# Four-layer residual GNN stack in one hand-synchronised kernel: one-hot scatter matmuls, indirect row gathers, PSUM rounds shared by PE, Vector and Scalar

A Trainium2 kernel in raw Bass, reviewed for correctness before it was run.

## The reference

~~~python
import numpy as np
import jax
import jax.numpy as jnp
def _softmax(x, axis=-1):
    return jax.nn.softmax(x, axis=axis)
def _gelu(x):
    return jax.nn.gelu(x, approximate=True)
def _silu(x):
    return jax.nn.silu(x)
def _sigmoid(x):
    return jax.nn.sigmoid(x)
def _layernorm(x, axis=-1, eps=1e-05):
    m = jnp.mean(x, axis=axis, keepdims=True)
    v = jnp.var(x, axis=axis, keepdims=True)
    return (x - m) / jnp.sqrt(v + eps)
def _scatter_add(tgt, idx, src, axis=0):
    return tgt.at[idx].add(src)
def _segment_sum(src, seg, n):
    return jax.ops.segment_sum(src, seg, n)
kernel_name = 'mk_gnn_resnorm_d4_gnn_r32_76701a'
def setup_inputs(seed: int=0):
    np.random.seed(seed)
    _w = jnp.asarray
    def _rec_inputs():
        import jax
        import jax.numpy as jnp
        _gk = jax.random.key(seed)
        x = -0.0003713 + 1 * jax.random.normal(jax.random.fold_in(_gk, 1), (3125, 128), jnp.float32)
        src = jax.random.randint(jax.random.fold_in(_gk, 2), (100000,), 0, 3125, jnp.int32)
        dst = jax.random.randint(jax.random.fold_in(_gk, 3), (100000,), 0, 3125, jnp.int32)
        _o = jnp.argsort(dst, stable=True)
        src = src[_o]
        dst = dst[_o]
        edge_weight = jax.random.uniform(jax.random.fold_in(_gk, 13), (100000,), jnp.float32, 0.0, 1)
        return (x, src, dst, edge_weight)
    x, src, dst, edge_weight = _rec_inputs()
    def _L0_gnn_setup():
        import jax, jax.numpy as jnp
        import numpy as np
        N = 3125
        E = 100000
        D_IN = 128
        D_OUT = 128
        key = jax.random.key(seed)
        k1, k2, k3, k4, k5, k6 = jax.random.split(key, 6)
        x = jax.random.normal(k1, (N, D_IN), dtype=jnp.float32)
        edge_row = jax.random.randint(k2, (E,), 0, N)
        edge_col = jax.random.randint(k3, (E,), 0, N)
        edge_val = jax.random.uniform(k4, (E,), dtype=jnp.float32)
        stdv = 1.0 / np.sqrt(D_OUT)
        weight = jax.random.uniform(k5, (D_IN, D_OUT), dtype=jnp.float32, minval=-stdv, maxval=stdv)
        bias = jax.random.uniform(k6, (D_OUT,), dtype=jnp.float32, minval=-stdv, maxval=stdv)
        return {'x': x, 'edge_row': edge_row, 'edge_col': edge_col, 'edge_val': edge_val, 'weight': weight, 'bias': bias}
    _L0_gnn_all = _L0_gnn_setup()
    _L0_gnn_in = {k: v for k, v in _L0_gnn_all.items() if k in ('weight', 'bias')}
    del _L0_gnn_all
    def _L1_gnn_setup():
        import jax, jax.numpy as jnp
        import numpy as np
        N_NODES = 3125
        N_EDGES = 18750
        DIM = 128
        key = jax.random.key(seed)
        k = jax.random.split(key, 6)
        h = jax.random.normal(k[0], (N_NODES, DIM), dtype=jnp.float32)
        edge_index = jax.random.randint(k[1], (2, N_EDGES), 0, N_NODES, dtype=jnp.int64)
        s = 1.0 / np.sqrt(DIM)
        W_self = jax.random.normal(k[2], (DIM, DIM), dtype=jnp.float32) * s
        b_self = jax.random.normal(k[3], (DIM,), dtype=jnp.float32) * s
        W_nei = jax.random.normal(k[4], (DIM, DIM), dtype=jnp.float32) * s
        b_nei = jax.random.normal(k[5], (DIM,), dtype=jnp.float32) * s
        return {'h': h, 'edge_index': edge_index, 'W_self': W_self, 'b_self': b_self, 'W_nei': W_nei, 'b_nei': b_nei}
    _L1_gnn_all = _L1_gnn_setup()
    _L1_gnn_in = {k: v for k, v in _L1_gnn_all.items() if k in ('W_self', 'b_self', 'W_nei', 'b_nei')}
    del _L1_gnn_all
    def _L2_gnn_setup():
        import jax, jax.numpy as jnp
        import numpy as np
        N_NODES = 50000
        N_EDGES = 25000
        D_IN = 128
        D_EMB = 128
        D_HID = 2 * D_EMB
        key = jax.random.key(seed)
        ks = jax.random.split(key, 9)
        x = jax.random.normal(ks[0], (N_NODES, D_IN), dtype=jnp.float32)
        edge_index = jax.random.randint(ks[1], (2, N_EDGES), 0, N_NODES, dtype=jnp.int32)
        s = 1.0 / np.sqrt(D_IN)
        W_l = jax.random.uniform(ks[2], (D_IN, D_HID), jnp.float32, -s, s)
        b_l = jax.random.uniform(ks[3], (D_HID,), jnp.float32, -s, s)
        W_r = jax.random.uniform(ks[4], (D_IN, D_HID), jnp.float32, -s, s)
        sh = 1.0 / np.sqrt(D_HID)
        Wm1 = jax.random.uniform(ks[5], (D_HID, D_HID), jnp.float32, -sh, sh)
        bm1 = jax.random.uniform(ks[6], (D_HID,), jnp.float32, -sh, sh)
        Wm2 = jax.random.uniform(ks[7], (D_HID, D_EMB), jnp.float32, -sh, sh)
        bm2 = jax.random.uniform(ks[8], (D_EMB,), jnp.float32, -sh, sh)
        return {'x': x, 'edge_index': edge_index, 'W_l': W_l, 'b_l': b_l, 'W_r': W_r, 'Wm1': Wm1, 'bm1': bm1, 'Wm2': Wm2, 'bm2': bm2}
    _L2_gnn_all = _L2_gnn_setup()
    _L2_gnn_in = {k: v for k, v in _L2_gnn_all.items() if k in ('W_l', 'b_l', 'W_r', 'Wm1', 'bm1', 'Wm2', 'bm2')}
    del _L2_gnn_all
    def _L3_gnn_setup():
        import jax, jax.numpy as jnp
        import numpy as np
        ALPHA = 0.2
        LN_EPS = 1e-05
        N_NODES = 3125
        N_EDGES = 50000
        F_IN = 128
        F_OUT = 128
        key = jax.random.key(seed)
        k_x, k_e, k_w, k_a = jax.random.split(key, 4)
        x = jax.random.normal(k_x, (N_NODES, F_IN), dtype=jnp.float32)
        edge = jax.random.randint(k_e, (2, N_EDGES), 0, N_NODES, dtype=jnp.int64)
        std_w = 1.414 * np.sqrt(2.0 / (F_IN + F_OUT))
        W = jax.random.normal(k_w, (F_IN, F_OUT), dtype=jnp.float32) * std_w
        std_a = 1.414 * np.sqrt(2.0 / (1 + 2 * F_OUT))
        a = jax.random.normal(k_a, (2 * F_OUT,), dtype=jnp.float32) * std_a
        bias = jnp.zeros((F_OUT,), dtype=jnp.float32)
        gamma = jnp.ones((F_OUT,), dtype=jnp.float32)
        beta = jnp.zeros((F_OUT,), dtype=jnp.float32)
        return {'input': x, 'edge': edge, 'W': W, 'a': a, 'bias': bias, 'gamma': gamma, 'beta': beta}
    _L3_gnn_all = _L3_gnn_setup()
    _L3_gnn_in = {k: v for k, v in _L3_gnn_all.items() if k in ('W', 'a', 'bias', 'gamma', 'beta')}
    del _L3_gnn_all
    return {'x': x, 'src': src, 'dst': dst, 'edge_weight': edge_weight, 'L0_gnn_weight': _L0_gnn_in['weight'], 'L0_gnn_bias': _L0_gnn_in['bias'], 'L1_gnn_W_self': _L1_gnn_in['W_self'], 'L1_gnn_b_self': _L1_gnn_in['b_self'], 'L1_gnn_W_nei': _L1_gnn_in['W_nei'], 'L1_gnn_b_nei': _L1_gnn_in['b_nei'], 'L2_gnn_W_l': _L2_gnn_in['W_l'], 'L2_gnn_b_l': _L2_gnn_in['b_l'], 'L2_gnn_W_r': _L2_gnn_in['W_r'], 'L2_gnn_Wm1': _L2_gnn_in['Wm1'], 'L2_gnn_bm1': _L2_gnn_in['bm1'], 'L2_gnn_Wm2': _L2_gnn_in['Wm2'], 'L2_gnn_bm2': _L2_gnn_in['bm2'], 'L3_gnn_W': _L3_gnn_in['W'], 'L3_gnn_a': _L3_gnn_in['a'], 'L3_gnn_bias': _L3_gnn_in['bias'], 'L3_gnn_gamma': _L3_gnn_in['gamma'], 'L3_gnn_beta': _L3_gnn_in['beta']}
def reference(x, src, dst, edge_weight, L0_gnn_weight, L0_gnn_bias, L1_gnn_W_self, L1_gnn_b_self, L1_gnn_W_nei, L1_gnn_b_nei, L2_gnn_W_l, L2_gnn_b_l, L2_gnn_W_r, L2_gnn_Wm1, L2_gnn_bm1, L2_gnn_Wm2, L2_gnn_bm2, L3_gnn_W, L3_gnn_a, L3_gnn_bias, L3_gnn_gamma, L3_gnn_beta):
    import jax
    import jax.numpy as jnp
    def _L0_gnn_ref(x, edge_row, edge_col, edge_val, weight, bias):
        import jax, jax.numpy as jnp
        import numpy as np
        N = 3125
        E = 100000
        D_IN = 128
        D_OUT = 128
        support = x @ weight
        msgs = support[edge_col] * edge_val[:, None]
        out = jax.ops.segment_sum(msgs, edge_row, num_segments=N)
        return out + bias
    def _L1_gnn_ref(h, edge_index, W_self, b_self, W_nei, b_nei):
        import jax, jax.numpy as jnp
        import numpy as np
        N_NODES = 3125
        N_EDGES = 18750
        DIM = 128
        src, dst = (edge_index[0], edge_index[1])
        n = h.shape[0]
        msgs = h[src]
        agg = jax.ops.segment_sum(msgs, dst, num_segments=n)
        deg = jax.ops.segment_sum(jnp.ones_like(dst, dtype=h.dtype), dst, num_segments=n)
        deg = jnp.clip(deg, 1.0, None)[:, None]
        mean = agg / deg
        out = h @ W_self.T + b_self + mean @ W_nei.T + b_nei
        return jax.nn.relu(out)
    def _L2_gnn_ref(x, edge_index, W_l, b_l, W_r, Wm1, bm1, Wm2, bm2):
        import jax, jax.numpy as jnp
        import numpy as np
        N_NODES = 50000
        N_EDGES = 25000
        D_IN = 128
        D_EMB = 128
        D_HID = 2 * D_EMB
        n = x.shape[0]
        src, dst = (edge_index[0], edge_index[1])
        msg = x[src]
        agg_sum = jax.ops.segment_sum(msg, dst, num_segments=n)
        deg = jax.ops.segment_sum(jnp.ones((src.shape[0],), x.dtype), dst, num_segments=n)
        agg = agg_sum / jnp.maximum(deg, 1.0)[:, None]
        h = jax.nn.relu(agg @ W_l + x @ W_r + b_l)
        h = jax.nn.relu(h @ Wm1 + bm1)
        return h @ Wm2 + bm2
    def _L3_gnn_ref(input, edge, W, a, bias, gamma, beta):
        import jax, jax.numpy as jnp
        import numpy as np
        ALPHA = 0.2
        LN_EPS = 1e-05
        N_NODES = 3125
        N_EDGES = 50000
        F_IN = 128
        F_OUT = 128
        N = input.shape[0]
        F = W.shape[1]
        src, dst = (edge[0], edge[1])
        h = input @ W + bias
        s_src = h @ a[:F]
        s_dst = h @ a[F:]
        e = jax.nn.leaky_relu(s_src[src] + s_dst[dst], ALPHA)
        e = jnp.exp(e - jnp.max(e))
        rowsum = jax.ops.segment_sum(e, src, num_segments=N) + 1e-08
        h_prime = jax.ops.segment_sum(e[:, None] * h[dst], src, num_segments=N)
        h_prime = h_prime / rowsum[:, None]
        h_prime = h_prime + input
        mu = jnp.mean(h_prime, axis=-1, keepdims=True)
        var = jnp.var(h_prime, axis=-1, keepdims=True)
        h_norm = (h_prime - mu) / jnp.sqrt(var + LN_EPS) * gamma + beta
        return jax.nn.elu(h_norm)
    edge_index = jnp.stack([src, dst])
    x = _layernorm(x + _L0_gnn_ref(x, src, dst, edge_weight, L0_gnn_weight, L0_gnn_bias), axis=-1)
    x = _layernorm(x + _L1_gnn_ref(x, edge_index, L1_gnn_W_self, L1_gnn_b_self, L1_gnn_W_nei, L1_gnn_b_nei), axis=-1)
    x = _layernorm(x + _L2_gnn_ref(x, edge_index, L2_gnn_W_l, L2_gnn_b_l, L2_gnn_W_r, L2_gnn_Wm1, L2_gnn_bm1, L2_gnn_Wm2, L2_gnn_bm2), axis=-1)
    x = _layernorm(x + _L3_gnn_ref(x, edge_index, L3_gnn_W, L3_gnn_a, L3_gnn_bias, L3_gnn_gamma, L3_gnn_beta), axis=-1)
    return x
_drawn_inputs = setup_inputs
def setup_inputs(seed=0):
    import zlib
    import numpy as np
    out = dict(_drawn_inputs(seed))
    spreads = {'L3_gnn_bias': (0.0, 0.1), 'L3_gnn_gamma': (1.0, 0.2), 'L3_gnn_beta': (0.0, 0.1)}
    factors = {'L2_gnn_b_l': 6.994, 'L2_gnn_bm1': 3.501}
    for name, (base, spread) in spreads.items():
        noise = np.random.default_rng([zlib.crc32(name.encode()), seed]).standard_normal(out[name].shape)
        drawn = base * np.exp(spread * noise) if base else spread * noise
        out[name] = jnp.asarray(drawn.astype(out[name].dtype))
    for name, factor in factors.items():
        out[name] = (out[name] * factor).astype(out[name].dtype)
    return out
~~~

## The kernel

A first version; none has passed the check yet.

The kernel runs all four graph layers with their residual layer norms in a single program, keeping features transposed in SBUF and storing each layer's node table to DRAM for the next gather. Edges are taken in 800 chunks of 125. GpSimd gathers rows, the Vector engine builds a one-hot matrix and weighted messages, and the PE accumulates the segment sum over seven PSUM banks. Dense steps go through numbered fill and evacuate rounds over the same banks, so each wait value follows from the round's position. Attention uses a global maximum, a scatter of the row sums and a scatter of the weighted rows, with the bias folded in as `B3 * rowsum`.

~~~python
from contextlib import ExitStack
import concourse.bass as bass
from concourse import mybir
ALU = mybir.AluOpType
ACT = mybir.ActivationFunctionType
AX_X = mybir.AxisListType.X
F32 = mybir.dt.float32
I32 = mybir.dt.int32
RMAX = bass.bass_isa.ReduceOp.max
LN_EPS = 1e-5
ALPHA = 0.2
SUM_EPS = 1e-8
def gnn_stack(nc, x_in, src, dst, edge_weight, w0, b0, w_selfT, b_self, w_neiT, b_nei,
              w_l, b_l, w_r, wm1, bm1, wm2, bm2, w3, a3, b3, gamma, beta, out):
    N, D = x_in.shape
    E = src.shape[0]
    P = 125
    H = N // P
    EC = E // P
    QB = 4
    QW = QB * P
    GROUPS = [(q * QW, min(QW, N - q * QW)) for q in range(-(-N // QW))]
    NQ = len(GROUPS)
    BLOCKS = [list(range(q * QB, min(H, (q + 1) * QB))) for q in range(NQ)]
    assert H * P == N and EC * P == E and EC % 2 == 0 and D == 128
    HALVES = w_l.shape[1] // D
    with ExitStack() as ctx:
        def sb(name, shape, dt=F32):
            return ctx.enter_context(nc.sbuf_tensor(name, shape, dt))
        def sem(name):
            return ctx.enter_context(nc.semaphore(name))
        acc = ctx.enter_context(nc.psum_tensor("acc", [128, 8, 512], F32))
        x = sb("x", [P, H, D])
        xT = sb("xT", [128, N])
        aggT = sb("aggT", [128, N])
        normT = sb("normT", [128, N])
        yT = sb("yT", [128, N])
        hidden = sb("hidden", [128, HALVES, N])
        x3 = sb("x3", [P, H, D])
        hid2 = [aggT, yT]
        src_i = sb("src_i", [P, EC], I32)
        dst_i = sb("dst_i", [P, EC], I32)
        src_f = sb("src_f", [P, EC])
        dst_f = sb("dst_f", [P, EC])
        w_e = sb("w_e", [P, EC])
        ones_e = sb("ones_e", [P, EC])
        s_of = [sb("s_of_dst", [P, EC]), sb("s_of_src", [P, EC])]
        node_iota = sb("node_iota", [P, N])
        ident = sb("ident", [128, 128])
        ones = sb("ones", [128, 128])
        zeros = sb("zeros", [P, 512])
        eps = sb("eps", [128, 1])
        W0, WS, WN, W3 = sb("W0", [D, D]), sb("WS", [D, D]), sb("WN", [D, D]), sb("W3", [D, D])
        WL, WR = sb("WL", [D, HALVES * D]), sb("WR", [D, HALVES * D])
        WM1 = sb("WM1", [D, HALVES, HALVES * D])
        WM2 = sb("WM2", [D, HALVES, D])
        A3 = sb("A3", [D, 2])
        B0, BS, BN_, B3, G3, BE3, BM2 = (sb(n, [D, 1]) for n in ("B0", "BS", "BN", "B3", "G3", "BE3", "BM2"))
        BL, BM1 = sb("BL", [D, HALVES]), sb("BM1", [D, HALVES])
        gidx = [sb(f"gidx{s}", [P, 1], I32) for s in range(2)]
        rows = [sb(f"rows{s}", [P, D]) for s in range(2)]
        srow = [sb(f"srow{s}", [P, 2]) for s in range(2)]
        msg = [sb(f"msg{s}", [P, D]) for s in range(2)]
        onehot = [sb(f"onehot{s}", [P, N]) for s in range(2)]
        stats = sb("stats", [P, H, 6])
        mv = sb("mv", [P, H, 2])
        rstd = sb("rstd", [P, H])
        s_node = sb("s_node", [P, H, 2])
        z_e = sb("z_e", [P, EC])
        e_e = sb("e_e", [P, EC])
        pmax = sb("pmax", [P, 1])
        pause = sb("pause", [P, 1])
        gmax = sb("gmax", [P, 1])
        tmp = sb("tmp", [128, QW])
        tmp2 = sb("tmp2", [128, QW])
        tables = [x_in] + [nc.dram_tensor(f"x{n}_tab", [N, D], F32, kind="Internal").ap() for n in (1, 2, 3)]
        s_table = nc.dram_tensor("s_tab", [N, 2], F32, kind="Internal").ap()
        loaded = sem("loaded")
        consts_ready = sem("consts_ready")
        dve_chain = sem("dve_chain")
        edges_ready = sem("edges_ready")
        gidx_ready = sem("gidx_ready")
        gathered = [sem(f"gathered{s}") for s in range(2)]
        sgathered = [sem(f"sgathered{s}") for s in range(2)]
        scol_done = sem("scol_done")
        msg_ready = sem("msg_ready")
        chunk_done = sem("chunk_done")
        scatter_done = sem("scatter_done")
        agg_out = sem("agg_out")
        mm_done = sem("mm_done")
        ev_dve = sem("ev_dve")
        ev_act = sem("ev_act")
        var_ready = sem("var_ready")
        std_ready = sem("std_ready")
        elu_in = sem("elu_in")
        elu_exp = sem("elu_exp")
        x_new = sem("x_new")
        table_ready = sem("table_ready")
        s_tab_ready = sem("s_tab_ready")
        exp_in = sem("exp_in")
        exp_out = sem("exp_out")
        max_in = sem("max_in")
        max_out = sem("max_out")
        out_ready = sem("out_ready")
        out_stored = sem("out_stored")
        ROUNDS = [("fwd0", ev_dve),
                  ("lin0", ev_dve), ("back0", ev_dve), ("fwd1", ev_dve),
                  ("lin1", ev_act), ("back1", ev_dve), ("fwd2", ev_dve),
                  ("l2h0", ev_act), ("l2h1", ev_act), ("l2m0", ev_act), ("l2m1", ev_act), ("l2o", ev_dve),
                  ("back2", ev_dve), ("fwd3", ev_dve),
                  ("h3", ev_dve), ("s3", ev_dve),
                  ("lin3", ev_dve), ("back3", ev_dve), ("fwd3n", ev_dve), ("back4", ev_dve)]
        NUMBER = {name: n for n, (name, _) in enumerate(ROUNDS)}
        def filled(name, q):
            return NQ * NUMBER[name] + q + 1
        def emptied(name, q):
            n = NUMBER[name]
            same = sum(1 for _, s in ROUNDS[:n] if s is ROUNDS[n][1])
            return ROUNDS[n][1], NQ * same + q + 1
        PASSES = ["agg0", "deg", "agg1", "agg2", "rowsum", "agg3"]
        GATHERS = [p for p in PASSES if p.startswith("agg")]
        NLOAD = 4
        loads = [(x[:], x_in.rearrange("(h p) d -> p h d", p=P)),
                 (src_i[:], src.rearrange("(p c) -> p c", p=P)),
                 (dst_i[:], dst.rearrange("(p c) -> p c", p=P)),
                 (w_e[:], edge_weight.rearrange("(p c) -> p c", p=P)),
                 (W0[:], w0), (WS[:], w_selfT), (WN[:], w_neiT), (W3[:], w3), (WL[:], w_l), (WR[:], w_r),
                 (WM1[:], wm1.rearrange("(k p) n -> p k n", p=D)),
                 (WM2[:], wm2.rearrange("(k p) n -> p k n", p=D)),
                 (A3[:], a3.rearrange("(k p) -> p k", p=D)),
                 (BL[:], b_l.rearrange("(k p) -> p k", p=D)),
                 (BM1[:], bm1.rearrange("(k p) -> p k", p=D)),
                 ] + [(t[:], v.rearrange("(p k) -> p k", k=1)) for t, v in
                      ((B0, b0), (BS, b_self), (BN_, b_nei), (B3, b3), (G3, gamma), (BE3, beta), (BM2, bm2))]
        block = ctx.enter_context(nc.Block())
        @block.sync
        def _(sp):
            with nc.allow_non_contiguous_dma(reason="a bias per feature: 128 short runs each"):
                for to, frm in loads:
                    sp.dma_start(to, frm).then_inc(loaded, 16)
            for layer in (1, 2, 3):
                sp.wait_ge(x_new, layer)
                sp.dma_start(tables[layer].rearrange("(h p) d -> p h d", p=P), x[:]).then_inc(table_ready, 16)
            sp.wait_ge(emptied("s3", NQ - 1)[0], emptied("s3", NQ - 1)[1])
            sp.dma_start(s_table.rearrange("(h p) k -> p h k", p=P), s_node[:]).then_inc(s_tab_ready, 16)
            sp.wait_ge(x_new, 4)
            sp.dma_start(out.rearrange("(h p) d -> p h d", p=P), x[:]).then_inc(out_stored, 16)
            sp.wait_ge(out_stored, 16)
            sp.wait_ge(table_ready, 48)
            sp.wait_ge(s_tab_ready, 16)
        @block.gpsimd
        def _(pool):
            nc.gpsimd.iota(node_iota[:], [[1, N]], base=0, channel_multiplier=0,
                           allow_small_or_imprecise_dtypes=True).then_inc(consts_ready, 1)
            nc.gpsimd.memset(ident[:], 0.0).then_inc(consts_ready, 1)
            pool.wait_ge(consts_ready, 2)
            nc.gpsimd.affine_select(out=ident[:], in_=ident[:], compare_op=ALU.not_equal, fill=1.0, base=0,
                                    pattern=[[-1, 128]], channel_multiplier=1).then_inc(consts_ready, 1)
            pool.wait_ge(loaded, 16 * len(loads))
            n_idx = [0]
            def gather_rows(name, idx, table):
                p, g = PASSES.index(name), GATHERS.index(name)
                with pool.Fori(0, EC // 2) as i:
                    for s in range(2):
                        pool.wait_ge(chunk_done, (EC + 2) * p + i * 2 + s + 1)
                        nc.gpsimd.tensor_copy(gidx[s][:], idx[:, bass.ds(i * 2 + s, 1)]).then_inc(gidx_ready, 1)
                        pool.wait_ge(gidx_ready, n_idx[0] + i * 2 + s + 1)
                        nc.gpsimd.tensor_tensor(pause[:], ident[0:P, 0:1], ident[0:P, 0:1], ALU.add)
                        nc.gpsimd.indirect_dma_start(
                            out=rows[s][:], out_offset=None, in_=table,
                            in_offset=bass.IndirectOffsetOnAxis(gidx[s][:, 0:1], 0)).then_inc(gathered[s], 16)
                n_idx[0] += EC
            gather_rows("agg0", dst_i, tables[0])
            pool.wait_ge(table_ready, 16)
            gather_rows("agg1", src_i, tables[1])
            pool.wait_ge(table_ready, 32)
            gather_rows("agg2", src_i, tables[2])
            pool.wait_ge(s_tab_ready, 16)
            for k, idx in enumerate((dst_i, src_i)):
                with pool.Fori(0, EC // 2) as i:
                    for s in range(2):
                        pool.wait_ge(scol_done, EC * k + i * 2 + s + 1)
                        nc.gpsimd.tensor_copy(gidx[s][:], idx[:, bass.ds(i * 2 + s, 1)]).then_inc(gidx_ready, 1)
                        pool.wait_ge(gidx_ready, n_idx[0] + i * 2 + s + 1)
                        nc.gpsimd.tensor_tensor(pause[:], ident[0:P, 0:1], ident[0:P, 0:1], ALU.add)
                        nc.gpsimd.indirect_dma_start(
                            out=srow[s][:], out_offset=None, in_=s_table,
                            in_offset=bass.IndirectOffsetOnAxis(gidx[s][:, 0:1], 0)).then_inc(sgathered[s], 16)
                n_idx[0] += EC
            pool.wait_ge(max_in, 1)
            nc.gpsimd.partition_all_reduce(gmax[:], pmax[:], P, RMAX).then_inc(max_out, 1)
            pool.wait_ge(table_ready, 48)
            gather_rows("agg3", dst_i, tables[3])
        @block.tensor
        def _(pe):
            def scatter(name):
                p = PASSES.index(name)
                for q, (c0, cw) in enumerate(GROUPS):
                    last = nc.tensor.matmul(acc[:, q, 0:cw], zeros[:, 0:D], zeros[:, 0:cw], start=True, stop=False)
                last.then_inc(chunk_done, 2)
                with pe.Fori(0, EC // 2) as i:
                    for s in range(2):
                        pe.wait_ge(msg_ready, EC * p + i * 2 + s + 1)
                        for q, (c0, cw) in enumerate(GROUPS):
                            last = nc.tensor.matmul(acc[:, q, 0:cw], msg[s][:], onehot[s][:, c0:c0 + cw],
                                                    start=False, stop=False)
                        last.then_inc(chunk_done, 1)
                for q, (c0, cw) in enumerate(GROUPS):
                    nc.tensor.matmul(acc[:, q, 0:cw], zeros[:, 0:D], zeros[:, 0:cw],
                                     start=False, stop=True).then_inc(scatter_done, 1)
            def fill(name, steps):
                before = ROUNDS[NUMBER[name] - 1][0] if NUMBER[name] else None
                for q, (c0, cw) in enumerate(GROUPS):
                    if before:
                        pe.wait_ge(*emptied(before, q))
                    steps(q, c0, cw).then_inc(mm_done, 1)
            def to_nodes(name, frm):
                def steps(q, c0, cw):
                    for j, b in enumerate(BLOCKS[q]):
                        last = nc.tensor.transpose(acc[0:P, q, j * D:(j + 1) * D], frm[:, b * P:(b + 1) * P], ident[:])
                    return last
                fill(name, steps)
            def to_features(name, frm):
                def steps(q, c0, cw):
                    for j, b in enumerate(BLOCKS[q]):
                        last = nc.tensor.transpose(acc[:, q, j * P:(j + 1) * P], frm[:, b, :], ident[0:P, 0:P])
                    return last
                fill(name, steps)
            def linear(name, terms):
                def steps(q, c0, cw):
                    for n, (w, v) in enumerate(terms):
                        last = nc.tensor.matmul(acc[:, q, 0:cw], w, v[:, c0:c0 + cw],
                                                start=(n == 0), stop=(n == len(terms) - 1))
                    return last
                fill(name, steps)
            pe.wait_ge(loaded, 16 * len(loads))
            pe.wait_ge(consts_ready, 3)
            pe.wait_ge(edges_ready, 1)
            to_features("fwd0", x)
            pe.wait_ge(*emptied("fwd0", NQ - 1))
            scatter("agg0")
            pe.wait_ge(agg_out, NQ)
            linear("lin0", [(W0[:], aggT)])
            to_nodes("back0", yT)
            to_features("fwd1", x)
            pe.wait_ge(*emptied("fwd1", NQ - 1))
            scatter("deg")
            pe.wait_ge(agg_out, 2 * NQ)
            scatter("agg1")
            pe.wait_ge(agg_out, 3 * NQ)
            linear("lin1", [(WS[:], xT), (WN[:], aggT)])
            pe.wait_ge(ev_act, NQ)
            pe.wait_ge(elu_in, NQ)
            to_nodes("back1", yT)
            to_features("fwd2", x)
            pe.wait_ge(*emptied("fwd2", NQ - 1))
            scatter("agg2")
            pe.wait_ge(agg_out, 4 * NQ)
            for k in range(HALVES):
                c = slice(k * D, (k + 1) * D)
                linear(f"l2h{k}", [(WL[:, c], aggT), (WR[:, c], xT)])
            for k in range(HALVES):
                c = slice(k * D, (k + 1) * D)
                linear(f"l2m{k}", [(WM1[:, j, c], hidden[:, j]) for j in range(HALVES)])
            linear("l2o", [(WM2[:, j, :], hid2[j]) for j in range(HALVES)])
            to_nodes("back2", yT)
            to_features("fwd3", x)
            linear("h3", [(W3[:], xT)])
            def node_terms(q, c0, cw):
                for j, b in enumerate(BLOCKS[q]):
                    last = nc.tensor.matmul(acc[0:P, q, 2 * j:2 * j + 2], hidden[:, 0, b * P:(b + 1) * P], A3[:],
                                            start=True, stop=True)
                return last
            fill("s3", node_terms)
            pe.wait_ge(*emptied("s3", NQ - 1))
            scatter("rowsum")
            pe.wait_ge(agg_out, 5 * NQ)
            scatter("agg3")
            pe.wait_ge(agg_out, 6 * NQ)
            linear("lin3", [(W3[:], aggT)])
            to_nodes("back3", yT)
            to_features("fwd3n", x3)
            to_nodes("back4", yT)
        @block.scalar
        def _(act):
            def roots(n):
                act.wait_ge(var_ready, n)
                nc.scalar.activation(rstd[:], mv[:, :, 1], ACT.Sqrt, bias=eps[0:P, :]).then_inc(std_ready, 1)
            def relus(name, to, bias):
                for q, (c0, cw) in enumerate(GROUPS):
                    act.wait_ge(mm_done, filled(name, q))
                    nc.scalar.activation(to[:, c0:c0 + cw], acc[:, q, 0:cw], ACT.Relu, bias=bias).then_inc(ev_act, 1)
            roots(1)
            relus("lin1", yT, BS[:])
            roots(2)
            for k in range(HALVES):
                relus(f"l2h{k}", hidden[:, k], BL[:, k:k + 1])
            for k in range(HALVES):
                relus(f"l2m{k}", hid2[k], BM1[:, k:k + 1])
            roots(3)
            act.wait_ge(exp_in, 1)
            nc.scalar.activation(e_e[:], z_e[:], ACT.Exp).then_inc(exp_out, 1)
            roots(4)
            for q, (c0, cw) in enumerate(GROUPS):
                act.wait_ge(elu_in, NQ + q + 1)
                nc.scalar.activation(tmp2[:, 0:cw], tmp[:, 0:cw], ACT.Exp).then_inc(elu_exp, 1)
            roots(5)
        @block.vector
        def _(dve):
            chain = [0]
            def link(ins):
                chain[0] += 1
                ins.then_inc(dve_chain, 1)
                dve.wait_ge(dve_chain, chain[0])
            def scatter(name, values, key, gather):
                p = PASSES.index(name)
                with dve.Fori(0, EC // 2) as i:
                    for s in range(2):
                        dve.wait_ge(chunk_done, (EC + 2) * p + i * 2 + s + 1)
                        nc.vector.tensor_scalar(onehot[s][:], node_iota[:], key[:, bass.ds(i * 2 + s, 1)], None,
                                                ALU.is_equal)
                        if gather:
                            dve.wait_ge(gathered[s], 16 * (EC // 2 * GATHERS.index(name)) + i * 16 + 16)
                        nc.vector.tensor_scalar(msg[s][:], rows[s][:] if gather else ones[0:P, :],
                                                values[:, bass.ds(i * 2 + s, 1)], None, ALU.mult
                                                ).then_inc(msg_ready, 1)
            def sums(name, to):
                p = PASSES.index(name)
                for q, (c0, cw) in enumerate(GROUPS):
                    dve.wait_ge(scatter_done, NQ * p + q + 1)
                    to(q, c0, cw).then_inc(agg_out, 1)
            def mean(q, c0, cw):
                return nc.vector.tensor_tensor(aggT[:, c0:c0 + cw], acc[:, q, 0:cw], normT[:, c0:c0 + cw], ALU.mult)
            def layer_norm(name, n, to):
                for q in range(NQ):
                    dve.wait_ge(mm_done, filled(name, q))
                    for j, b in enumerate(BLOCKS[q]):
                        last = nc.vector.bn_stats(stats[:, b, :], acc[0:P, q, j * D:(j + 1) * D])
                link(last)
                for b in range(H):
                    last = nc.vector.bn_aggr(mv[:, b, :], stats[:, b, :])
                last.then_inc(var_ready, 1)
                dve.wait_ge(std_ready, n)
                link(nc.vector.reciprocal(rstd[:], rstd[:]))
                for q in range(NQ):
                    for j, b in enumerate(BLOCKS[q]):
                        last = nc.vector.tensor_scalar(to[:, b, :], acc[0:P, q, j * D:(j + 1) * D], mv[:, b, 0:1],
                                                       rstd[:, b:b + 1], ALU.subtract, ALU.mult)
                    last.then_inc(ev_dve, 1)
                dve.wait_ge(*emptied(name, NQ - 1))
            def copies(name, to):
                for q, (c0, cw) in enumerate(GROUPS):
                    dve.wait_ge(mm_done, filled(name, q))
                    nc.vector.tensor_copy(to[:, c0:c0 + cw], acc[:, q, 0:cw]).then_inc(ev_dve, 1)
                dve.wait_ge(*emptied(name, NQ - 1))
            def add_x(name, bias):
                for q, (c0, cw) in enumerate(GROUPS):
                    dve.wait_ge(mm_done, filled(name, q))
                    nc.vector.scalar_tensor_tensor(out=yT[:, c0:c0 + cw], in0=acc[:, q, 0:cw], scalar=bias,
                                                   in1=xT[:, c0:c0 + cw], op0=ALU.add, op1=ALU.add).then_inc(ev_dve, 1)
            nc.vector.memset(ones[:], 1.0)
            nc.vector.memset(zeros[:], 0.0)
            nc.vector.memset(eps[:], LN_EPS)
            link(nc.vector.memset(ones_e[:], 1.0))
            dve.wait_ge(loaded, 16 * len(loads))
            dve.wait_ge(consts_ready, 3)
            nc.vector.tensor_copy(src_f[:], src_i[:])
            nc.vector.tensor_tensor(BS[:], BS[:], BN_[:], ALU.add)
            link(nc.vector.tensor_copy(dst_f[:], dst_i[:]))
            nc.vector.memset(tmp2[:, 0:1], 0.0).then_inc(edges_ready, 1)
            copies("fwd0", xT)
            scatter("agg0", w_e, src_f, True)
            sums("agg0", lambda q, c0, cw: nc.vector.tensor_copy(aggT[:, c0:c0 + cw], acc[:, q, 0:cw]))
            add_x("lin0", B0[:])
            layer_norm("back0", 1, x)
            link(nc.vector.memset(tmp2[:, 0:1], 0.0))
            nc.vector.memset(tmp2[:, 0:1], 0.0).then_inc(x_new, 1)
            copies("fwd1", xT)
            scatter("deg", ones_e, dst_f, False)
            sums("deg", lambda q, c0, cw: nc.vector.tensor_scalar(normT[:, c0:c0 + cw], acc[:, q, 0:cw], 1.0, None, ALU.max))
            dve.wait_ge(agg_out, 2 * NQ)
            link(nc.vector.reciprocal(normT[:], normT[:]))
            scatter("agg1", ones_e, dst_f, True)
            sums("agg1", mean)
            for q, (c0, cw) in enumerate(GROUPS):
                dve.wait_ge(*emptied("lin1", q))
                nc.vector.tensor_tensor(yT[:, c0:c0 + cw], yT[:, c0:c0 + cw], xT[:, c0:c0 + cw], ALU.add).then_inc(elu_in, 1)
            layer_norm("back1", 2, x)
            link(nc.vector.memset(tmp2[:, 0:1], 0.0))
            nc.vector.memset(tmp2[:, 0:1], 0.0).then_inc(x_new, 1)
            copies("fwd2", xT)
            scatter("agg2", ones_e, dst_f, True)
            sums("agg2", mean)
            add_x("l2o", BM2[:])
            layer_norm("back2", 3, x)
            link(nc.vector.memset(tmp2[:, 0:1], 0.0))
            nc.vector.memset(tmp2[:, 0:1], 0.0).then_inc(x_new, 1)
            copies("fwd3", xT)
            for q, (c0, cw) in enumerate(GROUPS):
                dve.wait_ge(mm_done, filled("h3", q))
                nc.vector.tensor_scalar(hidden[:, 0, c0:c0 + cw], acc[:, q, 0:cw], B3[:], None, ALU.add).then_inc(ev_dve, 1)
            for q in range(NQ):
                dve.wait_ge(mm_done, filled("s3", q))
                nb = len(BLOCKS[q])
                nc.vector.tensor_copy(s_node[:, q * QB:q * QB + nb, :].rearrange("p h k -> p (h k)"),
                                      acc[0:P, q, 0:2 * nb]).then_inc(ev_dve, 1)
            nc.vector.memset(tmp2[:, 0:1], 0.0).then_inc(scol_done, 2)
            for k in range(2):
                with dve.Fori(0, EC // 2) as i:
                    for s in range(2):
                        dve.wait_ge(sgathered[s], 16 * (EC // 2 * k) + i * 16 + 16)
                        nc.vector.tensor_copy(s_of[k][:, bass.ds(i * 2 + s, 1)], srow[s][:, 1 - k:2 - k]).then_inc(scol_done, 1)
            dve.wait_ge(scol_done, 2 * EC + 2)
            link(nc.vector.tensor_tensor(s_of[0][:], s_of[0][:], s_of[1][:], ALU.add))
            link(nc.vector.scalar_tensor_tensor(out=z_e[:], in0=s_of[0][:], scalar=ALPHA, in1=s_of[0][:],
                                                op0=ALU.mult, op1=ALU.max))
            nc.vector.tensor_reduce(pmax[:], z_e[:], AX_X, ALU.max).then_inc(max_in, 1)
            dve.wait_ge(max_out, 1)
            nc.vector.tensor_scalar(z_e[:], z_e[:], gmax[:], None, ALU.subtract).then_inc(exp_in, 1)
            dve.wait_ge(exp_out, 1)
            scatter("rowsum", e_e, src_f, False)
            sums("rowsum", lambda q, c0, cw: nc.vector.tensor_copy(normT[:, c0:c0 + cw], acc[:, q, 0:cw]))
            scatter("agg3", e_e, src_f, True)
            sums("agg3", lambda q, c0, cw: nc.vector.tensor_copy(aggT[:, c0:c0 + cw], acc[:, q, 0:cw]))
            for q, (c0, cw) in enumerate(GROUPS):
                c = slice(c0, c0 + cw)
                link(nc.vector.tensor_scalar(tmp[:, 0:cw], normT[:, c], SUM_EPS, None, ALU.add))
                link(nc.vector.reciprocal(tmp2[:, 0:cw], tmp[:, 0:cw]))
                dve.wait_ge(mm_done, filled("lin3", q))
                link(nc.vector.scalar_tensor_tensor(out=tmp[:, 0:cw], in0=normT[:, c], scalar=B3[:], in1=acc[:, q, 0:cw],
                                                    op0=ALU.mult, op1=ALU.add))
                link(nc.vector.tensor_tensor(tmp[:, 0:cw], tmp[:, 0:cw], tmp2[:, 0:cw], ALU.mult))
                nc.vector.tensor_tensor(yT[:, c], tmp[:, 0:cw], xT[:, c], ALU.add).then_inc(ev_dve, 1)
                dve.wait_ge(*emptied("lin3", q))
            layer_norm("back3", 4, x3)
            for q, (c0, cw) in enumerate(GROUPS):
                c = slice(c0, c0 + cw)
                dve.wait_ge(mm_done, filled("fwd3n", q))
                link(nc.vector.tensor_scalar(yT[:, c], acc[:, q, 0:cw], G3[:], BE3[:], ALU.mult, ALU.add))
                nc.vector.tensor_scalar(tmp[:, 0:cw], yT[:, c], 0.0, None, ALU.min).then_inc(elu_in, 1)
                dve.wait_ge(elu_exp, q + 1)
                link(nc.vector.scalar_tensor_tensor(out=tmp[:, 0:cw], in0=yT[:, c], scalar=0.0, in1=tmp2[:, 0:cw],
                                                    op0=ALU.max, op1=ALU.add))
                nc.vector.scalar_tensor_tensor(out=yT[:, c], in0=tmp[:, 0:cw], scalar=-1.0, in1=xT[:, c],
                                               op0=ALU.add, op1=ALU.add).then_inc(ev_dve, 1)
                dve.wait_ge(*emptied("fwd3n", q))
            layer_norm("back4", 5, x)
            link(nc.vector.memset(tmp2[:, 0:1], 0.0))
            nc.vector.memset(tmp2[:, 0:1], 0.0).then_inc(x_new, 1)
_INS = ["x", "src", "dst", "edge_weight", "L0_gnn_weight", "L0_gnn_bias", "L1_gnn_W_self", "L1_gnn_b_self",
        "L1_gnn_W_nei", "L1_gnn_b_nei", "L2_gnn_W_l", "L2_gnn_b_l", "L2_gnn_W_r", "L2_gnn_Wm1", "L2_gnn_bm1",
        "L2_gnn_Wm2", "L2_gnn_bm2", "L3_gnn_W", "L3_gnn_a", "L3_gnn_bias", "L3_gnn_gamma", "L3_gnn_beta"]
_TRANSPOSED = ("L1_gnn_W_self", "L1_gnn_W_nei")
def kernel(**inputs):
    import numpy as np
    import concourse.bacc as bacc
    from concourse.bass_utils import run_bass_kernel_spmd
    nc = bacc.Bacc("TRN2", target_bir_lowering=False, num_devices=1)
    arrays, args = {}, []
    for name in _INS:
        a = np.asarray(inputs[name])
        a = np.ascontiguousarray(a.T if name in _TRANSPOSED else a)
        arrays[f"in_{name}"] = a
        args.append(nc.dram_tensor(f"in_{name}", a.shape, mybir.dt.from_np(a.dtype), kind="ExternalInput").ap())
    out = nc.dram_tensor("out_x", inputs["x"].shape, F32, kind="ExternalOutput").ap()
    gnn_stack(nc, *args, out)
    r = run_bass_kernel_spmd(nc, [arrays], core_ids=[0])
    return r.results[0]["out_x"]
~~~

## The check

The check is the build for the chip, then a run in the instruction-level simulator with its race detector on. The run must end, and the outputs must be finite and agree with the reference within bounds. The ways it can end:

A. it passes
B. a data race: two accesses to the same memory (SBUF, PSUM or DRAM) that nothing orders, a PSUM bank conflict among them
C. a semaphore race: a wait that different increments can meet, or an increment or clear that is not ordered with a wait and can change what the wait sees
D. deadlock or hang: instructions wait on each other for ever, whether the build finds the cycle, the simulator stops, or the run times out
E. NaN or inf turns up in an output or on the way
F. wrong values: finite, but they differ from the reference by more than the check allows
G. a read of memory that was never written or still holds another tile's data, or an access out of bounds
H. the build refuses the kernel: no space, an operand or instruction that the hardware rules do not allow, or a check of the builder such as low-precision accumulation
I. the chip stops the program with an error

## The review, before the run

Sizes: N=3125, P=125, H=25, EC=800, and NQ=7 groups (six of 500 columns, one of 125). `acc` fills PSUM and uses seven banks. SBUF comes to about 188 KB per partition, inside the roughly 208 KiB usable.

**Scatter ring.** The opening zero matmuls add 2 to `chunk_done` and each chunk adds 1, so a pass adds 802. Chunk t waits for `(EC + 2) * p + t + 1`, which is reached only when chunk t-2 has finished on the PE. That releases `onehot[s]` and `msg[s]`. It also releases `rows[s]` and `gidx[s]`, because chunk t-2 required its message, which required its gather. Each `gathered[s]` therefore has one DMA in flight. Pass p+1 starts above the 802(p+1) left by pass p. `GATHERS.index` skips deg and rowsum correctly, and `msg_ready` totals 4800.

**Score gathers.** `scol_done` starts at 2 and rises by one per copy. The wait `EC * k + t + 1` frees slot t-2, also across k because EC is even. The final wait, 1602, is the exact total.

**Rounds.** `ROUNDS` matches the PE program order. `ev_act` serves lin1, l2h0, l2h1, l2m0 and l2m1; every other round adds 7 to `ev_dve`. Each fill of bank q waits for the previous round's evacuation of q. Each scatter opens after all evacuations, or after `agg_out` at a multiple of 7. Evacuation of bank q overlaps PE writes to other banks only, which is what the Trainium skill's "PSUM — Partial Sum Buffer" page requires.

**Buffers reused in place.**
- `yT` is both `hid2[1]` and the output of l2o. `add_x` writes only group q, after that group's matmul has signalled.
- `aggT` is overwritten by l2m0 only after the l2h rounds have read it.
- `x` is rewritten at back1 after agg1's gathers, which waited for `table_ready`. Later layers follow the same pattern.
- The row-sum copies into `normT` reach later Vector reads through `agg_out`, the PE and `chunk_done`.
- `tmp` and `tmp2` are ordered by `link`, `elu_in`, `elu_exp` and the waits on `ev_dve`.
- `rstd` alternates between engines through `var_ready` and `std_ready`.

**Same-engine dependencies.** `link` covers the in-place reciprocals, the `stats` read and the score chain. Increments on the last instruction of a group rely on in-order completion within an engine. `pause` is rewritten without its own semaphore, but a later Pool instruction's increment is waited for between rewrites. Pool does not wait for `affine_select` directly; its first `chunk_done` wait follows the PE's `consts_ready` wait.

**PSUM bits.** Each scatter bank opens with `start=True` over exactly its cw columns, accumulates, then closes. The transposes and two-column score matmuls sharing a bank are complete groups on disjoint columns, so a later start clears bits and not data. All bytes read have been written.

**Mathematics.** Layer 0 gathers dst and keys on src; layers 1 and 2 gather src and key on dst; layer 3 gathers dst and keys on src. `srow[s][:, 1 - k:2 - k]` takes the dst score first, then the src score. Only the two layer-1 weights need transposing, and the host does it. Leaky ReLU as `max(0.2s, s)`, ELU as `max + exp(min) - 1`, and the epsilons match. Exponent arguments are at most zero. Matmuls and accumulation stay fp32.

**Progress.** Every wait depends on an increment issued earlier in the dependency chain. Load waits use the full 16 times 22.

**Least trusted.** `partition_all_reduce(gmax[:], pmax[:], P, RMAX)` uses 125 channels, which do not fill the eighth Q7 core's 16 partitions; the Trainium skill's "GPSIMD Engine Reference" gives 16 partitions per core. A multiple-of-16 rule in the builder would refuse it. Next come `then_inc(chunk_done, 2)` and `then_inc(scol_done, 2)`: the Trainium skill's "Trainium Kernel Development and Optimization" page lists compute increments of 1. Register-offset scalar operands such as `key[:, bass.ds(i * 2 + s, 1)]` are a third builder risk. Nothing in the code shown establishes that any of the three is refused.

Chances: A 58%, B 9%, C 4%, D 4%, E 2%, F 6%, G 3%, H 13%, I 1%.

Forecast: A

## The result

The version passed the check.

## Why

The check ended cleanly, so no race, hang, refusal or wrong value showed on this input. No earlier try or run with a part left out is shown; the slips below are read from the code and were not run.

**Scatter ring.** A pass raises `chunk_done` by 2 for the opening zero matmuls and by 1 for each of 800 chunks, so by 802. Chunk t of pass p waits for `(EC + 2) * p + i * 2 + s + 1`, which is `802p + t + 1`. The opening 2 frees chunks 0 and 1; chunk 2 needs chunk 0 finished on the PE. That one wait frees `onehot[s]`, `msg[s]`, `rows[s]` and `gidx[s]`, because the chunk two back has finished on the PE, which required its message, and in a gathering pass the message required its gather. With an opening increment of 1, agg0 would end at 801 and deg would open at 802. In code order the PE would stop at its first `msg_ready` wait in deg, and Vector at its first `chunk_done` wait, for 803. The PE would wait for Vector's message and Vector for a finished PE chunk: a hang.

**Gather counts.** Each slot has its own `gathered[s]`, and the base is `16 * (EC // 2 * GATHERS.index(name))`. That is 400 gathers per slot per gathering pass, with deg and rowsum left out. With `PASSES.index` there, agg1 would wait for 801 gathers of slot 0 when only 400 plus the current one exist, and would never go on. One semaphore shared by both slots would let one gather's increments help meet the other's wait.

**PSUM banks.** Every fill after the first, `fwd0`, waits for `emptied(before, q)`. A scatter between rounds is outside that numbering, so the code adds waits such as `pe.wait_ge(agg_out, 3 * NQ)`. Without that one, `lin1` would see only the old `fwd1` evacuation, and could overwrite banks still being drained and read `aggT` before agg1's means were written.

**Score tables.** `scol_done` opens at 2 and grows by one per copy, so `EC * k + i * 2 + s + 1` frees the slot used two gathers earlier, also across k. `srow[s][:, 1 - k:2 - k]` takes column 1 for dst, then column 0 for src. Column 0 both times would give finite wrong attention.

**Table stores.** `table_ready` is shared by three stores, but a store starts only after the previous table's gathers, and those waited for the previous store. One store is in flight at a time.

**Numerics.** `h[dst]` contains the bias, so the weighted sum needs `scalar=B3[:]` times the row sum before division. The inputs make that bias nonzero, so leaving it out would change the values. Subtracting `gmax` keeps the exponent arguments at or below zero.

**Builder.** The pass shows that the 125-channel `partition_all_reduce`, the increments of 2 and the loop-indexed scalar columns were accepted.

The evidence does not settle whether the `pause` instruction before each indirect DMA is needed, nor how large the error margin is.

## On a chip

The pass leaves open whether the dense semaphore increments of PE, Vector and GpSimd behave under real timing, and whether the chip's `Sqrt`, `Exp` and fp32 matmuls stay inside the bounds. It also leaves open whether `pause` matters there. This rests on the code alone; nothing shown was run on a chip.

## The review in hindsight

The forecast was right. The deciding step was to work the shared counters out per pass: 802 for `chunk_done`, the two passes that `GATHERS.index` leaves out, and 1602 for the final `scol_done` wait. It then tied reuse of all four chunk buffers to the same `chunk_done` wait.

The largest chance outside A, 13% on H, rested on three builder rules that no line of the code supported. All three constructs were accepted, so the doubt was reasonable but empty here.

One part was thin. "Every wait depends on an increment issued earlier in the dependency chain" states the absence of a deadlock without walking a cycle. The ring of Pool, Vector and PE inside a gathering pass was the place to walk. Chunk t needs only chunk t-2 from the PE, and the opening increment of 2 starts both slots, so the ring has a first mover once the PE has opened the pass.

For the layers after back1 the `table_ready` argument was also covered only by "Later layers follow the same pattern". It holds because each store of `x` after the first waits for a layer whose gathers already waited for the previous store.

## What to carry to other kernels

When one semaphore counts across several passes of a ring, compute the total added per pass, opening credit included, and check that the first waits of the next pass start from that total. Where only some passes use a resource, index its counter by those passes alone. When numbered PSUM rounds are interrupted by work outside the numbering, look for an explicit wait on both sides of the interruption.
